# A change to a kernel

A Trainium2 kernel in raw Bass. Each change is traced through the code before it is run; then its result is given, and at the end why.

## The inputs

From the reference program:

~~~python
kernel_name = 'mk_hybrid_d2_jaxref_r8_12bae8'
~~~

The reference program's inputs, by name, type and shape:

~~~text
L0_attn_a_x: float32 [2, 512, 512]
L0_attn_a_w_q: float32 [512, 512]
L0_attn_a_w_k: float32 [512, 512]
L0_attn_a_w_v: float32 [512, 512]
L0_attn_a_w_o: float32 [512, 512]
L0_attn_b_W_in: float32 [2048, 512]
L0_attn_b_conv_w: float32 [1024, 4]
L0_attn_b_conv_b: float32 [1024]
L0_attn_b_W_x: float32 [64, 1024]
L0_attn_b_W_dt: float32 [1024, 32]
L0_attn_b_b_dt: float32 [1024]
L0_attn_b_A_log: float32 [1024, 16]
L0_attn_b_D: float32 [1024]
L0_attn_b_W_out: float32 [512, 1024]
L0_ffn_w_gate: float32 [1376, 512]
L0_ffn_b_gate: float32 [1376]
L0_ffn_w_up: float32 [1376, 512]
L0_ffn_b_up: float32 [1376]
L0_ffn_w_down: float32 [512, 1376]
L0_ffn_b_down: float32 [512]
L1_attn_a_wq: float32 [4096, 512]
L1_attn_a_wk: float32 [1024, 512]
L1_attn_a_wv: float32 [1024, 512]
L1_attn_a_wo: float32 [512, 4096]
L1_attn_b_w_gate: float32 [1376, 512]
L1_attn_b_w_up: float32 [1376, 512]
L1_attn_b_w_down: float32 [512, 1376]
L1_ffn_route_w: float32 [8, 512]
L1_ffn_A: float32 [8, 16, 512]
L1_ffn_Bw: float32 [8, 512, 16]
~~~

## The kernel

This version passes the check below. Parts that the changes do not touch are left out, as marked.

~~~python
from contextlib import ExitStack
import numpy as np
import concourse.bass as bass
from concourse import mybir
F32 = mybir.dt.float32
F32R = mybir.dt.float32r
I32 = mybir.dt.int32
BF16 = mybir.dt.bfloat16
ALU = mybir.AluOpType
ACT = mybir.ActivationFunctionType
AX = mybir.AxisListType
P = 128
B, L, H = 2, 512, 512
TT, HC = L // P, H // P
INTER = 1376
# ... lines 16 to 25 left out
A_VW = 32
BITS = 5
ARENA = 19300
TOPK = INTER // 2
TK_W = [512, 512, INTER - 1024]
LN_EPS, RMS_EPS = 1e-5, 1e-6
RING, RING_IN = 8, 4
HL = L // 2
QS = 8
def unit_names():
    names = [("aq", m) for m in range(HC)] + [("ak", m) for m in range(HC)]
    names += [("av", c) for c in range(HC)] + [("ao", c) for c in range(HC)]
    names += [(w, k) for k in range(FK) for w in ("fg", "fu", "fd")]
    names += [(w, i) for i in range(DT) for w in ("mx", "mg", "mo")]
    names += [("gv", i) for i in range(2 * HC)] + [("gk", g) for g in range(G_KV)]
    names += [(w, h) for h in range(G_KV * G_REP) for w in ("gq", "go")]
    names += [(w, j, c) for j in range(len(TK_W)) for w in ("tg", "tu") for c in range(HC)]
    names += [("td", k) for k in range(FK)]
    return names
UNIT_AT = {n: i for i, n in enumerate(unit_names())}
def schedule():
    s = []
    def ffn(b):
        s = []
        for k in range(FK + 1):
            s += [("fproj", b, k), ("fmul", b, k)] if k < FK else []
            s += [("fdown", b, k - 1)] if k else []
        return s
    def scan(b):
# ... lines 55 to 62 stand in the diff
            out.append(item)
            want = (n + 1) * len(c) // len(a)
            out += c[done:want]
            done = want
        return out
# ... lines 68 to 76 stand in the diff
    both = [("ln", 0), ("ln", 1)], [("lora", 0), ("lora", 1)]
    s += both[0] + both[1] + both[0] + [("topk", 0), ("topk", 1)] + both[0] + both[1]
    return s
def item_units(item):
    kind = item[0]
    if kind == "attn_qkv":
        return [("aq", m) for m in range(HC)] + [("ak", m) for m in range(HC)] + [("av", c) for c in range(HC)]
    if kind == "attn_out":
        return [("ao", c) for c in range(HC)]
    if kind == "fproj":
        return [("fg", item[2]), ("fu", item[2])]
    if kind == "fdown":
        return [("fd", item[2])]
    if kind == "mproj":
        return [("mx", i) for i in range(DT)]
    if kind == "mback":
        i = item[2]
        return ([("mg", i)] if i < DT else []) + ([("mo", i - 1)] if i else [])
    if kind == "gqa":
        out = [("gv", i) for i in range(2 * HC)] + [("gk", 0), ("gq", 0), ("gq", 1)]
        for h in range(GH):
            if h + 2 < GH:
                out.append(("gq", h + 2))
            if (h + 2) % G_REP == 0 and h + 2 < GH:
                out.append(("gk", (h + 2) // G_REP))
            if h % G_REP == 0 and h:
                out += [("go", h - G_REP + r) for r in range(G_REP)]
        return out + [("go", GH - G_REP + r) for r in range(G_REP)]
    if kind == "topk":
        return [(w, j, c) for j in range(len(TK_W)) for w in ("tg", "tu") for c in range(HC)] + [("td", k) for k in range(FK)]
    return []
def attention_banks():
    banks, n = {}, 0
    for g in range(-A_LEAD, A_HEADS):
        for r in range(TT):
            if g + A_LEAD < A_HEADS:
                banks[g + A_LEAD, r] = n % 2
                n += 1
            if r == 1 and turns_maxima(g):
                banks["maxima", (g + 1) // 2] = n % 2
                n += 1
    return banks
def turns_maxima(g):
    return g % 2 == 1 and 0 <= (g + 1) // 2 < A_HEADS // 2
def columns(widths):
    at, out = 0, {}
    for name, w in widths:
        out[name] = (at, at + w)
        at += w
    return out, at
CONST, CONST_W = columns([("ident", P), ("mask", P), ("key_scale", P), ("cos", L), ("sin", L), ("rev", E)])
SMALL, SMALL_W = columns([("b_gate", FK), ("b_up", FK), ("conv_w", DT * K_CONV), ("conv_b", DT), ("b_dt", DT), ("D", DT),
                          ("A_log", DT * N_ST), ("W_x", DT * 64), ("W_dt", D_IN), ("route_A", HC * (E * R_LORA + E)), ("Bw", H)])
SEMS = """const_in small_in bdown_in x_in x_out unit_in_0 unit_in_1 unit_in_2 unit_in_3
unit_hi unit_split unit_used consts_ready eps_set negA_exp dve_step act_step x_added
ln_stat ln_sqrt ln_rows ln_turned ln_hi ln_lo
a_proj a_hi a_lo a_stack_out_0 a_stack_out_1 a_stack_in_0 a_stack_in_1 a_stack_in_2 a_v a_v_kept a_ones
a_scores a_max a_max_split a_max_turned a_max_rows a_max_in_0 a_max_in_1 a_scores_T a_exp a_values a_quad_kept a_quad_turned a_normed o_turned o_hi o_lo a_out
f_gate f_up f_gated f_mul f_split f_acc
m_proj m_pad_zero m_pad m_conv m_silu m_ssm m_ssm_kept m_rms_in m_rms_sqrt m_rows m_turned m_rows_kept m_bc_out m_bc_in_0 m_bc_in_1
m_dt_pre m_dt_exp m_dt_ln m_dt_clip m_dt_sub m_dtx m_dA m_u m_h m_hc m_y m_y_kept
# ... lines 138 to 144 stand in the diff
    total, done = 0, {}
    for it in items:
        n = per.get(it[0], 0)
        if it[0] == "fdown" and it[2] == FK - 1 or it[0] == "mback" and it[2] == DT:
            n = TT
        total += n
        done[it[1]] = total if n else done.get(it[1], 0)
    return done
def hybrid_layers(nc, x_d, units_d, const_d, small_d, bdown_d, out_d):
    items = schedule()
    order = [u for it in items for u in item_units(it)]
    down_units = [u for u, name in enumerate(order) if name[0] in ("fd", "mo", "td")]
    row_done = added_by_row(items)
    first_unit, n = [], 0
    for it in items:
        first_unit.append(n)
        n += len(item_units(it))
    with ExitStack() as ctx:
        def sb(name, shape, dt=F32):
            return ctx.enter_context(nc.sbuf_tensor(name, shape, dt))
        s = {n: ctx.enter_context(nc.semaphore(n)) for n in SEMS}
        unit_in = [s["unit_in_0"], s["unit_in_1"], s["unit_in_2"], s["unit_in_3"]]
        stack_in = [s["a_stack_in_0"], s["a_stack_in_1"], s["a_stack_in_2"]]
        bc_in = [s["m_bc_in_0"], s["m_bc_in_1"]]
        max_in = [s["a_max_in_0"], s["a_max_in_1"]]
        stack_out = [s["a_stack_out_0"], s["a_stack_out_1"]]
        const = sb("const_sb", [P, CONST_W])
# ... lines 172 to 179 left out
        x = sb("x_sb", [P, B, TT, H])
        hT_hi = sb("hT_hi", [P, B, HC, L], F32R)
        hT_lo = sb("hT_lo", [P, B, HC, L], F32R)
# ... lines 183 to 190 left out
        f_hi = sb("f_hi", [P, 2, 512], F32R)
        f_lo = sb("f_lo", [P, 2, 512], F32R)
# ... lines 193 to 232 left out
        g_k_hi, g_k_lo = f_hi, f_lo
# ... lines 234 to 243 left out
        k_s, k_u, k_abs = cut("k", TT * INTER, TT), cut("k", TT * INTER, TT), cut("k", TT * INTER, TT)
        k_eq = cut("k", INTER)
        k_junk = cut("k", INTER, 2, BF16)
        k_sign = k_eq[:, :].bitcast(BF16)
        k_sum, k_low, k_high = cut("k", 2), cut("k", 1, 1, I32), cut("k", 1, 1, I32)
        k_cnt, k_drop = cut("k", TT), cut("k", TT)
        k_t, k_cand, k_ok = cut("k", TT, 1, I32), cut("k", TT, 1, I32), cut("k", TT, 1, I32)
# ... lines 251 to 256 left out
        ps = ctx.enter_context(nc.psum_tensor("ps", [P, 8, 512], F32))
# ... lines 258 to 266 left out
        def counting(eng, step=None):
            made, seen, uses = {}, {}, {}
            def did(ins, sem=None):
                sem = step if sem is None else sem
                ins.then_inc(sem, 1)
                made[sem.name] = made.get(sem.name, 0) + 1
                eng.wait_ge(sem, made[sem.name])
            def go(ins, sem=None):
                sem = step if sem is None else sem
                ins.then_inc(sem, 1)
                made[sem.name] = made.get(sem.name, 0) + 1
            def own(sem, back):
                if made.get(sem.name, 0) > back:
                    eng.wait_ge(sem, made[sem.name] - back)
            def need(sem, k=1):
                seen[sem.name] = seen.get(sem.name, 0) + k
                eng.wait_ge(sem, seen[sem.name])
# ... lines 284 to 293 left out
            return dict(did=did, go=go, own=own, need=need, reuse=reuse, f_reuse=f_reuse, skip_f=skip_f)
        block = ctx.enter_context(nc.Block())
        @block.sync
        def _(sp):
# ... lines 298 to 315 left out
            for n, it in enumerate(items):
                nxt = first_unit[n] + len(item_units(it))
                b = it[1]
                if it[0] == "attn_qkv":
                    load_units(first_unit[n] + 2 * HC)
# ... lines 321 to 323 left out
                                c["need"](sem)
# ... lines 325 to 329 left out
                elif it[0] == "attn_heads":
# ... lines 331 to 348 left out
                elif it[0] == "mturn":
# ... lines 350 to 354 left out
                elif it[0] == "scan" and it[2:] in ((0, DT - 1, 1), (1, 0, 0)):
                    load_units(first_unit[n] + RING_IN)
                    left = it[4] * QS // 2
                    sp.wait_ge(s["m_u"], (2 * b + 1) * DT * N_ST // 2 - left)
                    sp.wait_ge(s["m_hc"], (2 * b + 1) * DT * N_ST // 2 - left)
                    load_bc(b, 1, 1 - it[4])
# ... lines 361 to 363 left out
            for b in range(B):
                sp.wait_ge(s["x_added"], row_done[b])
                sp.dma_start(out_d[b].rearrange("(t p) h -> p t h", p=P), x[:, b]).then_inc(s["x_out"], 16)
            sp.wait_ge(s["x_out"], 16 * B)
        @block.gpsimd
        def _(pool):
            c = counting(pool)
            need = c["need"]
            at, ropes = {"u": 0}, {"all": 0, "q": 0}
            pool.wait_ge(s["const_in"], 16)
            def split_units(upto):
                while at["u"] < min(upto, len(order)):
                    u = at["u"]
                    raw, r = w_in[:, u % RING_IN], u % RING
                    pool.wait_ge(unit_in[u % RING_IN], 16 * (u // RING_IN + 1))
                    if u >= RING:
                        pool.wait_ge(s["unit_used"], u - RING + 1)
                    c["did"](nc.gpsimd.tensor_scalar(w_hi[:, r], raw, 1.0, 1.0, ALU.mult, ALU.mult), s["unit_hi"])
                    c["did"](nc.gpsimd.tensor_tensor(w_lo[:, r], raw, w_hi[:, r].bitcast(F32), ALU.subtract), s["unit_split"])
                    at["u"] += 1
            for n, it in enumerate(items):
                if it[0] == "scan":
                    _, b, half, i, q = it
                    split_units(min(first_unit[n] + RING - 1, first_unit[n] + 4))
                    if q == 0 and i % 2 == 0:
                        c["need"](s["m_dtx"])
                    if i == 0:
                        pool.wait_ge(bc_in[q], 16 * 4 * (2 * b + half + 1))
                    for st in range(q * QS, (q + 1) * QS, 2):
                        c["reuse"]("m_u", s["m_h"], 2, 2)
# ... lines 394 to 399 stand in the diff
                        if name[0] not in ("gk", "gq"):
                            continue
                        split_units(first_unit[n] + min(k + RING - 1, len(names)))
                        need(s["g_swap"], 2)
                        sw = g_sw[:, ropes["all"] % 2]
                        c["did"](nc.gpsimd.tensor_tensor(sw, sw, col("sin"), ALU.mult), s["g_rot"])
                        ropes["all"] += 1
                        if name[0] == "gq":
                            need(s["g_q_high"])
                            r = ropes["q"] % 2
                            c["did"](nc.gpsimd.tensor_tensor(g_q_lo[:, r], g_qk[:, r], g_q_hi[:, r].bitcast(F32), ALU.subtract), s["g_q_split"])
                            ropes["q"] += 1
                    split_units(first_unit[n] + len(names))
                else:
                    split_units(first_unit[n] + len(item_units(it)))
        @block.tensor
        def _(pe):
            c = counting(pe)
            need = c["need"]
            T = nc.tensor
            drains, drained = {}, {}
            at = {"u": 0, "owed": 0, "stacks": [0, 0, 0], "maxima": [0, 0]}
            def claim(bank, sem):
                if bank in drained:
                    pe.wait_ge(*drained[bank])
                drains[sem.name] = drains.get(sem.name, 0) + 1
                drained[bank] = (sem, drains[sem.name])
                return ps[:, bank]
            def mm(out, lhsT, rhs, start, stop, sem=None):
# ... lines 429 to 431 left out
                elif at["owed"]:
# ... lines 433 to 450 left out
            def project(bank_ap, name, b, sem):
                hi, lo = unit(name)
                for k in range(HC):
                    w = slice(k * P, (k + 1) * P)
                    mm3(bank_ap, hi[:, w], lo[:, w], hT_hi[:, b, k], hT_lo[:, b, k], k == 0, k == HC - 1,
# ... lines 456 to 468 left out
            def ln(b):
                need(s["ln_rows"], TT)
                turn_tiles(xn, s["ln_turned"], s["ln_lo"])
                need(s["ln_lo"], HC)
            def attn_qkv(b):
# ... lines 474 to 476 left out
                for t in range(TT):
                    rows(claim(t, s["a_v_kept"]), [("av", k) for k in range(HC)], hT_hi[:, b], hT_lo[:, b], t, H, s["a_v"])
                release(HC)
                need(s["a_v_kept"], TT)
            def attn_heads(b):
                if b == 0:
                    need(s["a_ones"], 2 * TT + 1)
                for g in range(-A_LEAD, A_HEADS + 2):
                    for r in range(TT):
# ... lines 486 to 497 left out
                        if 0 <= g < A_HEADS:
# ... lines 499 to 501 left out
                            bank = 2 + r // 2 * 2
                            if r % 2 == 0:
                                if bank + 1 in drained:
                                    pe.wait_ge(*drained[bank + 1])
                                claim(bank, s["a_exp"])
                                drained[bank + 1] = drained[bank]
                            mm(ps[:, bank + r % 2], a_k[0:66, g % 6, w], a_q[0:66, g % 6], True, True, s["a_scores_T"] if r % 2 else None)
                        if 0 < g <= A_HEADS:
                            head = g - 1
                            bank, rows_at = 6 + head // 4 % 2, head % 4 * A_VW
                            if r % 2 == 0:
                                need(s["a_exp"])
                            if (head % 4, r) == (0, 0):
                                claim(bank, s["a_quad_kept"])
                            ins = T.matmul(ps[rows_at:rows_at + A_VW, bank], a_v[:, r, head * A_VW:(head + 1) * A_VW],
# ... lines 517 to 524 left out
            def attn_out(b):
# ... lines 526 to 528 left out
                for t in range(TT):
                    rows(claim(4 + t % 2, s["x_added"]), [("ao", k) for k in range(HC)], a_oT_hi, a_oT_lo, t, H, s["a_out"])
                release(HC)
            def down(name, k, last, split, acc, kp=P):
                need(split)
                hi, lo = unit(name)
                for t in range(TT):
                    if k == 0:
                        claim(t, s["x_added"])
                    w = slice(t * P, (t + 1) * P)
                    mm3(ps[:, t], f_hi[0:kp, k % 2, w], f_lo[0:kp, k % 2, w], hi[0:kp], lo[0:kp], k == 0, k == last,
# ... lines 540 to 546 left out
            def mproj(b):
                for i in range(DT):
                    project(claim(4 + i % 2, s["m_pad"]), ("mx", i), b, s["m_proj"])
            def mssm(b):
# ... lines 551 to 556 left out
            def mturn(b):
# ... lines 558 to 563 left out
            def scan(b, half, i, q):
                def time_steps(i):
                    o = claim(6, s["m_dt_clip"])
                    for r in range(2):
                        mm(o[:, r * HL:(r + 1) * HL], col("W_dt", (i + r) * P, (i + r + 1) * P)[0:R_DT],
                           m_ssmT[0:R_DT, half * HL:(half + 1) * HL], True, True, s["m_dt_pre"] if r else None)
                if (half, i, q) == (0, 0, 0):
                    scan_first(b)
                if (i, q) == (0, 0):
                    time_steps(0)
                if q == 0:
                    if i % 2 and i + 1 < DT:
                        time_steps(i + 1)
                    claim(7, s["m_y_kept"])
                for st in range(q * QS, (q + 1) * QS, 2):
                    need(s["m_hc"])
                    slot = st // 2 % 2 * 2
                    mm(ps[:, 7], ident, m_hc[:, slot:slot + 2].rearrange("p a t -> p (a t)"), st == 0, st == N_ST - 2, s["m_y"])
# ... lines 582 to 587 left out
            def gqa(b):
                for half in range(2):
                    for t in range(TT):
                        rows(claim(t, s["g_v_kept"]), [("gv", half * HC + k) for k in range(HC)], hT_hi[:, b], hT_lo[:, b], t, 512, s["g_v"])
                    release(HC)
                def claim_rope(bank):
                    o = claim(bank, s["g_swap"])
                    drains["g_swap"] += 1
                    drained[bank] = (s["g_swap"], drains["g_swap"])
# ... lines 597 to 601 left out
                def scores(h):
# ... lines 603 to 607 left out
                    for t in range(TT):
                        bank, at_s = g_bank[t]
                        if t:
                            o = claim(bank, s["g_exp"]) if t > 1 else ps[:, bank]
                        else:
                            o = claim(bank, s["g_exp"])
# ... lines 614 to 633 left out
                def out_rows(g, tiles):
                    if 0 in tiles:
                        need(s["g_lo"], G_REP)
                    for t in tiles:
                        o = claim(g_out_bank[t], s["x_added"])
                        for r in range(G_REP):
                            hi, lo = unit(("go", g * G_REP + r), r)
# ... lines 641 to 663 left out
            def lora(b):
                for t in range(TT):
                    o = claim(4 + t // 2, s["l_read"]) if t % 2 == 0 else ps[:, 4 + t // 2]
                    a, w = t % 2 * EW, slice(t * P, (t + 1) * P)
                    for k in range(HC):
                        mm3(o[:, a:a + EW], hT_hi[:, b, k, w], hT_lo[:, b, k, w], ra_hi[:, k * EW:(k + 1) * EW],
# ... lines 670 to 675 left out
                for t in range(TT):
                    mm(claim(t, s["x_added"]), l_whT[:, t * P:(t + 1) * P], col("Bw"), True, True, s["l_out"])
            def topk(b):
                for j, w in enumerate(TK_W):
                    for kind, sem, drain, bank in (("tg", s["k_gate"], s["k_silu"], 0), ("tu", s["k_up"], s["k_up_kept"], 4)):
                        for t in range(TT):
                            rows(claim(bank + t, drain), [(kind, j, k) for k in range(HC)], hT_hi[:, b], hT_lo[:, b], t, w, sem)
                        release(HC)
                need(s["k_masked"], TT)
                for k in range(FK + 1):
                    if k < FK:
                        kp = min(P, INTER - k * P)
                        o = claim(4 + k % 2, s["k_lo"])
                        for t in range(TT):
                            turn(o[0:kp, t * P:(t + 1) * P], k_s[:, t, k * P:k * P + kp], s["k_turned"] if t == TT - 1 else None)
                    if k:
                        down(("td", k - 1), k - 1, FK - 1, s["k_lo"], s["k_acc"], min(P, INTER - (k - 1) * P))
            stages = dict(ln=ln, attn_qkv=attn_qkv, attn_heads=attn_heads, attn_out=attn_out, fproj=fproj, fdown=fdown, mproj=mproj, mssm=mssm, mturn=mturn,
                          scan=scan, mback=mback, gqa=gqa, lora=lora, topk=topk)
# ... lines 695 to 697 left out
            for it in items:
                if it[0] in stages:
                    stages[it[0]](*it[1:])
        @block.scalar
        def _(act):
            c = counting(act, s["act_step"])
            did, go, need, reuse = c["did"], c["go"], c["need"], c["reuse"]
            A = nc.scalar.activation
            heads_done = {"a": 0, "g": 0, "swap": 0, "counts": 0}
            def ln(b):
                need(s["ln_stat"])
                did(A(sd[:, :], mv[:, :, 1], ACT.Sqrt, bias=eps[:, 0:1]), s["ln_sqrt"])
                for k in range(HC):
                    need(s["ln_turned"])
                    did(A(hT_hi[:, b, k], ps[:, k], ACT.Copy), s["ln_hi"])
# ... lines 713 to 744 left out
            def mproj(b):
# ... lines 746 to 754 left out
            def mssm(b):
                need(s["m_rms_in"])
                did(A(m_rms, m_rms, ACT.Sqrt, bias=eps[:, 1:2]), s["m_rms_sqrt"])
            def mturn(b):
                need(s["m_turned"])
                did(A(m_ssmT[0:64, :], ps[0:64, 7], ACT.Copy), s["m_rows_kept"])
            def scan(b, half, i, q):
                def time_steps(i):
                    need(s["m_dt_pre"])
                    reuse("m_e", s["m_dt_sub"])
                    for r in range(2):
                        did(A(m_e[:, r], ps[:, 6, r * HL:(r + 1) * HL], ACT.Abs, bias=col("b_dt", i + r, i + r + 1)))
                    did(A(m_e, m_e, ACT.Exp, scale=-1.0), s["m_dt_exp"])
                    did(A(m_l, m_e, ACT.Ln, bias=1.0), s["m_dt_ln"])
                if (i, q) == (0, 0):
                    time_steps(0)
                if q == 0 and i % 2 == 0:
                    need(s["m_dtx"])
                for st in range(q * QS, (q + 1) * QS):
                    reuse("m_dA", s["m_h"], 4)
                    did(A(m_dA[:, st % 4], m_dt[:, i % 4], ACT.Exp, scale=negA[:, i * N_ST + st:i * N_ST + st + 1]), s["m_dA"])
                if q == 0 and i % 2 and i + 1 < DT:
                    time_steps(i + 1)
# ... lines 778 to 782 left out
            def gqa(b):
# ... lines 784 to 787 left out
                def swap(bank):
# ... lines 789 to 792 left out
                    did(A(sw[0:64, :], ps[64:128, bank], ACT.Copy), s["g_swap"])
                    did(A(sw[64:128, :], ps[0:64, bank], ACT.Copy), s["g_swap"])
                def exp(t):
                    bank, at_s = g_bank[t]
# ... lines 797 to 800 left out
                    did(A(g_p[t], g_s0 if t == 0 else ps[:, bank, at_s:at_s + (t + 1) * P], ACT.Exp, bias=g_sh[:, t:t + 1],
# ... lines 802 to 838 left out
            def topk(b):
                lo = 0
                for w in TK_W:
                    for t in range(TT):
                        need(s["k_gate"])
                        did(A(k_s[:, t, lo:lo + w], ps[:, t, 0:w], ACT.Silu), s["k_silu"])
                        did(A(k_abs[:, t, lo:lo + w], k_s[:, t, lo:lo + w], ACT.Abs), s["k_abs"])
                    lo += w
                first = heads_done["counts"]
                def one_bit(counts, cands):
                    act.wait_ge(s["k_cand"], cands + 1)
                    for r in range(2):
                        A(k_sign[:, r * INTER:(r + 1) * INTER], k_abs[:, 2 + r], ACT.Sign, bias=k_cand.bitcast(F32)[:, 2 + r:3 + r], scale=-1.0,
                          accum_out=k_sum[:, r:r + 1]).then_inc(s["k_count"], 1)
                    act.wait_ge(s["k_count"], counts + 2)
                one_bit(first, first // 2)
                with act.Fori(0, 30 // BITS) as r:
                    for j in range(BITS):
                        one_bit(r * (2 * BITS) + (first + 2 + 2 * j), r * BITS + (first // 2 + 1 + j))
                heads_done["counts"] += 62
                for k in range(FK):
                    kp = min(P, INTER - k * P)
                    need(s["k_turned"])
                    c["f_reuse"]()
                    did(A(f_hi[0:kp, k % 2], ps[0:kp, 4 + k % 2], ACT.Copy), s["k_hi"])
            stages = dict(ln=ln, attn_qkv=attn_qkv, attn_heads=attn_heads, attn_out=attn_out, fmul=fmul, mproj=mproj, mssm=mssm, mturn=mturn,
                          scan=scan, mback=mback, gqa=gqa, lora=lora, topk=topk)
            act.wait_ge(s["small_in"], 16)
            act.wait_ge(s["eps_set"], 2)
            did(A(negA[:, :], col("A_log"), ACT.Exp), s["negA_exp"])
            act.wait_ge(s["consts_ready"], 1)
            for it in items:
                if it[0] == "fmul" or it[0] == "mback" and it[2] < DT:
                    c["skip_f"]()
                if it[0] in stages:
                    stages[it[0]](*it[1:])
        @block.vector
        def _(dve):
            c = counting(dve, s["dve_step"])
            did, go, need, reuse = c["did"], c["go"], c["need"], c["reuse"]
            V = nc.vector
            done = {"a": 0, "g": 0, "bits": 0, "cands": 0, "swap": 0}
            own, held = c["own"], []
            def split(hi, lo, src, sem):
# ... lines 883 to 889 stand in the diff
                own(s["dve_step"], 0)
                for t in range(TT - 1):
                    go(V.bn_aggr(mv[:, t], stat[:, t]))
                did(V.bn_aggr(mv[:, TT - 1], stat[:, TT - 1]), s["ln_stat"])
                need(s["ln_sqrt"])
                did(V.reciprocal(sd[:, :], sd[:, :]))
                for t in range(TT):
# ... lines 897 to 903 stand in the diff
                    for t in range(TT):
                        did(V.memset(heads[:, t, :, A_DK:A_DK + 1], 1.0), s["a_ones"])
                        did(V.memset(heads[:, t, :, A_DK + 1:A_VW], 0.0), s["a_ones"])
                for m in range(2 * HC):
                    need(s["a_hi"])
                    reuse(f"a_lo{m % 2}", stack_out[m % 2], 1, 4 * 16)
                    did(V.tensor_tensor(a_lo[:, m % 2], ps[:, 4 + m % 2], a_hi[:, m % 2].bitcast(F32), ALU.subtract), s["a_lo"])
            def attn_heads(b):
                if b == 0:
                    did(V.memset(a_k[64:66, :, :].bitcast(F32), 1.0), s["a_ones"])
                for g in range(-A_LEAD, A_HEADS + 3):
                    n = g + A_LEAD
                    for r in range(TT):
                        if n < A_HEADS:
                            need(s["a_scores"])
                            if n % 2 == 0 and r == 0:
                                own(s["a_max_split"], 0)
                            k = n % 2 * TT + r
                            go(V.reduce_max(a_max[:, n // 2 % 2, k:k + 1], ps[:, a_bank[n, r]], AX.X), s["a_max"])
                        if r == 0 and g > 4 and g % 4 == 1:
                            quad = (g - 5) // 4
                            dve.wait_ge(s["a_values"], A_HEADS * b + g - 1)
                            reuse("a_quad", s["a_quad_turned"])
                            did(V.tensor_copy(a_quad, ps[:, 6 + quad % 2]), s["a_quad_kept"])
                        if r == 0 and g > 4 and g % 4 == 2:
                            quad = (g - 6) // 4
                            need(s["a_quad_turned"])
                            o = ps[:, 6 + quad % 2].rearrange("p (t h d) -> p t h d", t=TT, h=4)
                            did(V.reciprocal(a_inv.rearrange("p (t h) -> p t h", t=TT), o[:, :, :, A_DK]))
                            did(V.tensor_tensor(a_o[:, :, 64 * quad:64 * quad + 64].rearrange("p t (h d) -> p t h d", h=4), o[:, :, :, 0:A_DK],
                                                across(a_inv.rearrange("p (t h) -> p t h", t=TT), A_DK), ALU.mult), s["a_normed"])
                    if n < A_HEADS and n % 2 == 1:
                        top, hl = a_max[:, n // 2 % 2], a_max_hl[:, n // 2 % 2]
                        own(s["a_max"], 0)
                        reuse("a_max_hl", s["a_max_turned"], 2)
                        did(V.tensor_scalar(hl[:, 0:8], top, -1.0, None, ALU.mult))
                        did(V.scalar_tensor_tensor(hl[:, 8:16], top, -1.0, hl[:, 0:8].bitcast(F32), ALU.mult, ALU.subtract), s["a_max_split"])
            def attn_out(b):
                for k in range(HC):
                    need(s["o_hi"])
                    did(V.tensor_tensor(a_oT_lo[:, k], ps[:, k], a_oT_hi[:, k].bitcast(F32), ALU.subtract), s["o_lo"])
# ... lines 945 to 951 left out
            def fmul(b, k):
                if k == 0:
                    for t in range(TT):
                        did(V.tensor_tensor(x[:, b, t], x[:, b, t], bdown[:, :], ALU.add))
                need(s["f_gated"])
                need(s["f_up"])
                did(V.scalar_tensor_tensor(f_s[:, :], ps[:, 5], col("b_up", k, k + 1), f_g[:, :], ALU.add, ALU.mult), s["f_mul"])
                c["f_reuse"]()
                split(f_hi[:, k % 2], f_lo[:, k % 2], f_s[:, :], s["f_split"])
# ... lines 961 to 963 left out
            def mproj(b):
                did(V.memset(m_pad[:, :, 0:K_CONV - 1], 0.0), s["m_pad_zero"])
                for i in range(DT):
# ... lines 967 to 971 left out
                    did(V.tensor_scalar(acc, m_pad[:, i % 2, 0:L], w[0], col("conv_b", i, i + 1), ALU.mult, ALU.add))
                    for j in range(1, K_CONV):
                        did(V.scalar_tensor_tensor(acc, m_pad[:, i % 2, j:j + L], w[j], acc, ALU.mult, ALU.add),
                            s["m_conv"] if j == K_CONV - 1 else None)
            def mssm(b):
                need(s["m_ssm"])
                did(V.tensor_copy(m_ssm, ps[:, 6, 0:TT * 64].rearrange("p (t f) -> p t f", t=TT)), s["m_ssm_kept"])
                did(V.tensor_tensor(m_sq, m_ssm, m_ssm, ALU.mult))
                parts = ((0, R_DT), (R_DT, R_DT + N_ST), (R_DT + N_ST, R_DT + 2 * N_ST))
                for k, (lo, hi) in enumerate(parts):
                    ms = m_rms[:, k * TT:(k + 1) * TT]
                    did(V.reduce_sum(ms, m_sq[:, :, lo:hi], AX.X))
                    did(V.tensor_scalar(ms, ms, 1.0 / (hi - lo), None, ALU.mult), s["m_rms_in"] if k == 2 else None)
                need(s["m_rms_sqrt"])
                did(V.reciprocal(m_rms, m_rms))
                for k, (lo, hi) in enumerate(parts):
                    did(V.tensor_tensor(m_ssm[:, :, lo:hi], m_ssm[:, :, lo:hi], across(m_rms[:, k * TT:(k + 1) * TT], hi - lo),
                                        ALU.mult), s["m_rows"] if k == 2 else None)
            def scan(b, half, i, q):
                tokens = slice(half * HL, (half + 1) * HL)
                def time_steps_1(i):
                    need(s["m_dt_exp"])
                    for r in range(2):
                        go(V.tensor_scalar(m_dt[:, i % 4 + r], ps[:, 6, r * HL:(r + 1) * HL], col("b_dt", i + r, i + r + 1), 0.0,
                                           ALU.add, ALU.max), s["m_dt_clip"] if r else None)
                    did(V.tensor_scalar(m_v, m_e, 1.0, 1.0, ALU.add, ALU.subtract))
                    did(V.tensor_tensor(m_v, m_v, m_e, ALU.subtract))
                def time_steps_2(i):
                    dt = m_dt[:, i % 4:i % 4 + 2]
                    need(s["m_dt_ln"])
                    did(V.tensor_tensor(m_v, m_l, m_v, ALU.subtract), s["m_dt_sub"])
                    did(V.tensor_tensor(dt, dt, m_v, ALU.add))
                    did(V.tensor_tensor(m_dtx[:, i % 4:i % 4 + 2], dt, m_xs[:, i:i + 2, tokens], ALU.mult), s["m_dtx"])
                def skip():
# ... lines 1006 to 1008 left out
                    did(V.scalar_tensor_tensor(y, y, col("D", pi, pi + 1), ps[:, 7, 0:HL], ALU.mult, ALU.add))
                    did(V.tensor_tensor(y, y, ps[:, 7, HL:L], ALU.add), s["m_y_kept"])
                def times_c(st):
                    slot = st // 2 % 2 * 2
                    reuse("m_hc", s["m_y"], 2)
                    own(s["m_h"], 0 if st == (q + 1) * QS - 2 else 1)
                    if half == 0:
                        at = i * N_ST + st
                        go(V.tensor_copy(m_last[:, at:at + 2].unsqueeze(2), m_h[:, slot:slot + 2, HL - 1:HL]))
                    go(V.tensor_tensor(m_hc[:, slot:slot + 2], m_h[:, slot:slot + 2], m_bc[:, N_ST + st:N_ST + st + 2], ALU.mult), s["m_hc"])
# ... lines 1019 to 1021 left out
                for st in range(q * QS, (q + 1) * QS, 2):
                    slot = st // 2 % 2 * 2
                    need(s["m_u"])
                    own(s["m_hc"], 0)
                    for r in range(2):
                        need(s["m_dA"])
                        at = i * N_ST + st + r
                        go(V.tensor_tensor_scan(m_h[:, slot + r], m_dA[:, slot + r], m_u[:, slot + r],
                                                m_last[:, at:at + 1] if half else 0.0, ALU.mult, ALU.add), s["m_h"])
# ... lines 1031 to 1034 left out
                    if q == 1 and i % 2 and i + 1 < DT:
                        if st == QS:
                            time_steps_1(i + 1)
                        elif st == QS + 4:
                            time_steps_2(i + 1)
                times_c((q + 1) * QS - 2)
                own(s["m_hc"], 0)
# ... lines 1042 to 1045 left out
            def mback(b, i):
                if i < DT:
                    need(s["f_gated"])
                    did(V.tensor_tensor(f_s[:, :], m_xs[:, i], f_g[:, :], ALU.mult), s["f_mul"])
                    c["f_reuse"]()
                    split(f_hi[:, i % 2], f_lo[:, i % 2], f_s[:, :], s["f_split"])
                else:
                    add_accumulators(b, s["f_acc"])
            def gqa(b):
                def times_cos(out, bank, sem):
                    need(sem)
                    did(V.tensor_tensor(out, ps[:, bank], col("cos"), ALU.mult), s["g_cos"])
                def rope(out, part):
                    need(s["g_rot"])
                    did(V.tensor_tensor(out, part, g_sw[:, done["swap"] % 2], ALU.add), s["g_roped"])
                    done["swap"] += 1
                def rope_k(g):
# ... lines 1063 to 1065 left out
                    did(V.tensor_tensor(g_k0_lo[:, g], k0, g_k0_hi[:, g].bitcast(F32), ALU.subtract))
                    go(V.tensor_scalar(g_kk[:, 0:SYS], g_kk[:, 0:SYS], 0.5, None, ALU.mult))
                    did(V.tensor_scalar(g_kk[:, SYS:IMG], g_kk[:, SYS:IMG], 1.5, None, ALU.mult))
# ... lines 1069 to 1073 left out
                def top(t, src=None):
                    bank, at_s = g_bank[t]
                    return V.reduce_max(g_max[:, t:t + 1], ps[:, bank, at_s:at_s + (t + 1) * P] if src is None else src, AX.X)
                def shifts(t):
                    pair = slice(t, t + 2)
                    did(V.tensor_scalar(g_sh[:, pair], g_max[:, pair], -G_HD ** -0.5, None, ALU.mult), s["g_shift"])
                def norms(t):
                    need(s["g_exp"], 2)
                    did(V.reciprocal(g_inv[:, t:t + 2], g_sum[:, t:t + 2]))
                    go(V.tensor_scalar(g_p[t], g_p[t], g_inv[:, t:t + 1], None, ALU.mult), s["g_p"])
                    go(V.tensor_scalar(g_p[t + 1], g_p[t + 1], g_inv[:, t + 1:t + 2], None, ALU.mult), s["g_p"])
# ... lines 1085 to 1090 left out
                def values_low(h):
                    need(s["g_hi"])
                    did(V.tensor_tensor(g_a_lo[:, h % G_REP], ps[:, 6], g_a_hi[:, h % G_REP].bitcast(F32), ALU.subtract), s["g_lo"])
                def add(t):
# ... lines 1095 to 1101 left out
                for h in range(GH):
                    adds = h % G_REP == 1 and h > 1
                    need(s["g_scores"])
                    go(top(1))
                    did(V.tensor_tensor(g_s0, ps[:, 0, 0:P], col("key_scale"), ALU.mult))
                    did(V.tensor_tensor(g_s0, g_s0, col("mask"), ALU.add))
                    did(top(0, g_s0))
                    shifts(0)
                    if adds:
                        add(0)
                    need(s["g_scores"])
                    go(top(2))
# ... lines 1114 to 1119 left out
                    if adds:
                        add(1)
                    norms(2)
                    if adds:
                        add(2)
                        add(3)
# ... lines 1126 to 1136 left out
                for t in range(TT):
                    add(t)
            def lora(b):
# ... lines 1140 to 1145 left out
                did(V.tensor_tensor(l_rank, l_eq, col("rev").unsqueeze(1).broadcast_to([P, TT, E]), ALU.mult))
                did(V.reduce_max(l_first, l_rank, AX.X))
                did(V.tensor_tensor(l_hot, l_rank, across(l_first, E), ALU.is_equal))
                did(V.tensor_tensor(l_hot, l_hot, across(l_max, E), ALU.mult))
                for t in range(TT):
                    did(V.tensor_tensor(l_wh[:, t].rearrange("p (e r) -> p e r", e=E), l_h[:, t, 0:er].rearrange("p (e r) -> p e r", e=E),
                                        across(l_hot[:, t], R_LORA), ALU.mult), s["l_wh"] if t == TT - 1 else None)
# ... lines 1153 to 1155 left out
            def topk(b):
                lo = 0
                for w in TK_W:
                    for t in range(TT):
                        need(s["k_up"])
                        need(s["k_silu"])
                        did(V.tensor_tensor(k_u[:, t, lo:lo + w], ps[:, 4 + t, 0:w], k_s[:, t, lo:lo + w], ALU.mult), s["k_up_kept"])
                    lo += w
                need(s["k_abs"], TT * len(TK_W))
                did(V.memset(k_t, 0))
                for j in range(BITS):
                    go(V.memset(k_bit[:, j:j + 1], 1 << 30 - j))
                did(V.memset(k_ok, 0))
                cands, steps, counts = done["cands"], done["bits"], 2 * done["cands"]
                def one_bit(j, cands, steps, counts):
                    V.tensor_scalar(k_cand, k_t, k_bit[:, j:j + 1], None, ALU.bitwise_or).then_inc(s["k_cand"], 1)
                    dve.wait_ge(s["k_cand"], cands + 1)
                    for t in range(2):
                        V.tensor_scalar(k_junk[:, t], k_abs[:, t], k_cand.bitcast(F32)[:, t:t + 1], None, ALU.is_lt, ALU.add,
                                        accum_out=k_cnt[:, t:t + 1]).then_inc(s["k_bits"], 1)
                    dve.wait_ge(s["k_bits"], steps + 2)
                    V.tensor_scalar(k_ok[:, 0:2], k_cnt[:, 0:2], TOPK - 0.5, -1.0, ALU.is_lt, ALU.mult).then_inc(s["k_bits"], 1)
                    dve.wait_ge(s["k_count"], counts + 2)
                    V.tensor_scalar(k_ok[:, 2:4], k_sum, 2.0 * TOPK - INTER - 0.5, -1.0, ALU.is_lt, ALU.mult).then_inc(s["k_bits"], 1)
                    dve.wait_ge(s["k_bits"], steps + 4)
                    V.scalar_tensor_tensor(k_t, k_ok, k_bit[:, j:j + 1], k_t, ALU.bitwise_and, ALU.bitwise_or).then_inc(s["k_bits"], 1)
                    dve.wait_ge(s["k_bits"], steps + 5)
                def next_bits(shift, steps):
                    V.tensor_scalar(k_bit, k_bit, shift, None, ALU.logical_shift_right).then_inc(s["k_bits"], 1)
                    dve.wait_ge(s["k_bits"], steps + 1)
                one_bit(0, cands, steps, counts)
                next_bits(1, steps + 5)
                with dve.Fori(0, 30 // BITS) as r:
                    for j in range(BITS):
                        one_bit(j, r * BITS + (cands + 1 + j), r * (5 * BITS + 1) + (steps + 6 + 5 * j), r * (2 * BITS) + (counts + 2 + 2 * j))
                    next_bits(BITS, r * (5 * BITS + 1) + (steps + 6 + 5 * BITS))
                done["cands"] += 31
                done["bits"] += 6 + 30 // BITS * (5 * BITS + 1)
                thr = k_t.bitcast(F32)
                for t in range(2, TT):
                    th, up = thr[:, t:t + 1], k_ok[:, t:t + 1]
                    did(V.tensor_scalar(k_junk[:, 0], k_abs[:, t], th, None, ALU.is_le, ALU.add, accum_out=k_cnt[:, t:t + 1]))
                    did(V.tensor_scalar(up, k_cnt[:, t:t + 1], TOPK - 0.5, None, ALU.is_lt))
                    did(V.tensor_scalar(k_low, k_t[:, t:t + 1], 0xFFFF, None, ALU.bitwise_and))
                    did(V.tensor_scalar(k_high, k_t[:, t:t + 1], 16, None, ALU.logical_shift_right))
                    did(V.tensor_tensor(k_low, k_low, up, ALU.add))
                    did(V.tensor_scalar(up, k_low, 16, None, ALU.logical_shift_right))
                    did(V.tensor_tensor(k_high, k_high, up, ALU.add))
                    did(V.tensor_scalar(k_low, k_low, 0xFFFF, None, ALU.bitwise_and))
                    did(V.tensor_scalar(k_high, k_high, 16, None, ALU.logical_shift_left))
                    did(V.tensor_tensor(k_t[:, t:t + 1], k_high, k_low, ALU.bitwise_or))
                for t in range(TT):
                    th = thr[:, t:t + 1]
                    did(V.tensor_scalar(k_junk[:, 0], k_abs[:, t], th, None, ALU.is_lt, ALU.add, accum_out=k_cnt[:, t:t + 1]))
                    did(V.tensor_scalar(k_drop[:, t:t + 1], k_cnt[:, t:t + 1], -1.0, TOPK + 0.5, ALU.mult, ALU.add))
# ... lines 1211 to 1223 stand in the diff
            did(V.memset(eps[:, 0:1], LN_EPS), s["eps_set"])
            did(V.memset(eps[:, 1:2], RMS_EPS), s["eps_set"])
            dve.wait_ge(s["const_in"], 16)
            dve.wait_ge(s["small_in"], 16)
            dve.wait_ge(s["bdown_in"], 16)
            dve.wait_ge(s["x_in"], 32)
            did(V.tensor_copy(ident_r[:, :], ident))
            did(V.tensor_copy(mask_r[:, :], col("mask")))
            split(ra_hi[:, :], ra_lo[:, :], col("route_A"), None)
            dve.wait_ge(s["negA_exp"], 1)
            did(V.tensor_scalar(negA[:, :], negA[:, :], -1.0, None, ALU.mult), s["consts_ready"])
            for it in items:
                if it[0] in stages:
                    stages[it[0]](*it[1:])
def unit_block(name, w):
    def out_tile(m, rows):
        part = np.zeros((P, H), np.float32)
        part[:rows.shape[0]] = rows
        return part.T.reshape(HC, P, P).transpose(1, 0, 2).reshape(P, HC * P)
    def in_rows(cols):
        part = np.zeros((P, 512), np.float32)
        part[:cols.shape[1], :cols.shape[0]] = cols.T
        return part
    kind, k = name[0], name[1]
    r = slice(k * P, (k + 1) * P)
    if kind in ("aq", "ak", "fg", "fu", "mx", "gq", "gk"):
        src = w[dict(aq="L0_attn_a_w_q", ak="L0_attn_a_w_k", fg="L0_ffn_w_gate", fu="L0_ffn_w_up", mx="L0_attn_b_W_in",
# ... lines 1251 to 1254 left out
    if kind in ("av", "ao", "fd", "mo", "go", "td"):
        src = w[dict(av="L0_attn_a_w_v", ao="L0_attn_a_w_o", fd="L0_ffn_w_down", mo="L0_attn_b_W_out", go="L1_attn_a_wo",
# ... lines 1257 to 1263 left out
    return in_rows(src[k * 512:k * 512 + TK_W[k], c])
# ... lines 1265 to 1318 left out
~~~

## The check

Each version is built for the chip and then run in the instruction-level simulator with its race detector on. The run must end, and the outputs must be finite and agree with the reference within bounds. A version can fail by a data race, a semaphore race, a deadlock, NaN or inf, wrong values, a read of memory that it has not written, or a refusal by the build. The simulator fills memory that was never written with NaN and refuses most reads of bytes that still belong to an earlier tile. The race detector takes semaphore waits and drains, with what follows from them, as order. Queue order serves between TensorE's matmuls and transposes, except in the row-tile case below; on another engine it does not order a compute instruction's write after an earlier compute instruction's read, whatever the distance. It also counts as data races, when nothing orders them, two engines on one PSUM bank and 32-partition quadrant, reads included; two matmuls from different row tiles of one tiling mode into one bank and quadrant; and two Pool instructions in which different Q7 cores both read or both write the same 16 partitions, the cores being counted from each operand's start partition. A wait on an engine's compute instruction covers its earlier compute instructions. Most reads of SBUF or PSUM bytes last written under another tensor's name are refused, padding included.

## Change 1, to the kernel above

~~~diff
--- before.py
+++ after.py
@@ -55,8 +55,8 @@
         return [("scan", b, half, i, q) for half in range(2) for i in range(DT) for q in range(N_ST // QS)]
     def back(b):
         return [("mback", b, i) for i in range(DT + 1)]
-    def front(b, c):
-        return [("mproj", b), ("mssm", b)] + c[:3] + [("mturn", b)] + c[3:]
+    def front(b):
+        return [("mproj", b), ("mssm", b), ("mturn", b)]
     def mix(a, c):
         out, done = [], 0
         for n, item in enumerate(a):
@@ -68,9 +68,9 @@
     s += [("ln", 0), ("attn_qkv", 0), ("ln", 1), ("attn_heads", 0), ("attn_out", 0)]
     s += [("attn_qkv", 1), ("ln", 0), ("attn_heads", 1), ("attn_out", 1)]
     s += ffn(0)[:1] + [("ln", 1)] + ffn(0)[1:]
-    s += ffn(1)[:1] + [("ln", 0)] + ffn(1)[1:2] + front(0, ffn(1)[2:8]) + mix(scan(0), ffn(1)[8:])
+    s += ffn(1)[:1] + [("ln", 0)] + ffn(1)[1:2] + front(0) + mix(scan(0), ffn(1)[2:])
     s += back(0)[:1] + [("ln", 1)] + back(0)[1:]
-    s += [("ln", 0)] + front(1, ffn(0)[:6]) + mix(scan(1), ffn(0)[6:])
+    s += front(1) + [("ln", 0)] + mix(scan(1), ffn(0))
     s += back(1)[:1] + [("ln", 0)] + back(1)[1:]
     s += [("ln", 1)] + ffn(1) + [("ln", 1)]
     s += [("gqa", 0), ("gqa", 1)]
@@ -138,7 +138,7 @@
 g_v g_v_kept g_k g_q g_swap g_cos g_rot g_roped g_q_high g_k_split g_q_split g_scores g_shift g_exp g_p g_turned g_pT_act g_pT_dve
 g_values g_hi g_lo g_out
 l_h l_read l_wh l_turned l_kept l_out
-k_bits k_cand k_count k_gate k_up k_silu k_up_kept k_abs k_masked k_turned k_hi k_lo k_acc
+k_bits k_cand k_count k_mask k_gate k_up k_silu k_up_kept k_abs k_masked k_turned k_hi k_lo k_acc
 """.split()
 def added_by_row(items):
     per = dict(attn_out=TT, gqa=TT * G_KV, lora=TT, topk=TT)
@@ -394,6 +394,12 @@
                         slot = st // 2 % 2 * 2
                         c["did"](nc.gpsimd.tensor_tensor(m_u[:, slot:slot + 2], m_dtx[:, i % 4].unsqueeze(1).broadcast_to([P, 2, HL]),
                                                       m_bc[:, st:st + 2], ALU.mult), s["m_u"])
+                elif it[0] == "topk":
+                    split_units(first_unit[n] + 2 * len(TK_W) * HC)
+                    for t in range(TT):
+                        need(s["k_mask"])
+                        c["did"](nc.gpsimd.tensor_tensor(k_s[:, t], k_u[:, t], k_abs[:, t], ALU.mult), s["k_masked"])
+                    split_units(first_unit[n] + len(item_units(it)))
                 elif it[0] == "gqa":
                     names = item_units(it)
                     for k, name in enumerate(names):
@@ -883,7 +889,7 @@
                 did(V.tensor_copy(hi, src))
                 did(V.tensor_tensor(lo, src, hi.bitcast(F32), ALU.subtract), sem)
             def add_rows(b, t, bank):
-                did(V.tensor_tensor(x[:, b, t], x[:, b, t], ps[:, bank], ALU.add), s["x_added"])
+                go(V.tensor_tensor(x[:, b, t], x[:, b, t], ps[:, bank], ALU.add), s["x_added"])
             def ln(b):
                 for t in range(TT):
                     go(V.bn_stats(stat[:, t], x[:, b, t]))
@@ -897,7 +903,7 @@
                     go(V.tensor_scalar(xn[:, t], x[:, b, t], mv[:, t, 0:1], sd[:, t:t + 1], ALU.subtract, ALU.mult), s["ln_rows"])
                 for k in range(HC):
                     need(s["ln_hi"])
-                    did(V.tensor_tensor(hT_lo[:, b, k], ps[:, k], hT_hi[:, b, k].bitcast(F32), ALU.subtract), s["ln_lo"])
+                    go(V.tensor_tensor(hT_lo[:, b, k], ps[:, k], hT_hi[:, b, k].bitcast(F32), ALU.subtract), s["ln_lo"])
             def attn_qkv(b):
                 if b == 0:
                     heads = a_v.rearrange("p t (h d) -> p t h d", h=A_HEADS)
@@ -1211,13 +1217,12 @@
                     did(V.tensor_scalar(k_eq, k_abs[:, t], th, None, ALU.is_equal))
                     did(V.tensor_tensor_scan(k_s[:, t], k_eq, k_eq, 0.0, ALU.add, ALU.max))
                     did(V.scalar_tensor_tensor(k_eq, k_s[:, t], k_drop[:, t:t + 1], k_eq, ALU.is_gt, ALU.mult))
-                    did(V.scalar_tensor_tensor(k_eq, k_abs[:, t], th, k_eq, ALU.is_gt, ALU.add))
-                    did(V.tensor_tensor(k_s[:, t], k_u[:, t], k_eq, ALU.mult), s["k_masked"])
+                    did(V.scalar_tensor_tensor(k_abs[:, t], k_abs[:, t], th, k_eq, ALU.is_gt, ALU.add), s["k_mask"])
                 for k in range(FK):
                     kp = min(P, INTER - k * P)
                     need(s["k_hi"])
                     c["f_reuse"]()
-                    did(V.tensor_tensor(f_lo[0:kp, k % 2], ps[0:kp, 4 + k % 2], f_hi[0:kp, k % 2].bitcast(F32), ALU.subtract), s["k_lo"])
+                    go(V.tensor_tensor(f_lo[0:kp, k % 2], ps[0:kp, 4 + k % 2], f_hi[0:kp, k % 2].bitcast(F32), ALU.subtract), s["k_lo"])
                 add_accumulators(b, s["k_acc"])
             stages = dict(ln=ln, attn_qkv=attn_qkv, attn_heads=attn_heads, attn_out=attn_out, fmul=fmul, fdown=fdown, mproj=mproj, mssm=mssm,
                           scan=scan, mback=mback, gqa=gqa, lora=lora, topk=topk)
~~~

### Trace

1. The hunks, in order.
 - `front(b)` loses its `c` argument and lists `mproj`, `mssm`, `mturn` back to back.
 - The main schedule: `mix(scan(0), ffn(1)[2:])`; `front(1)` now precedes `("ln", 0)`; `mix(scan(1), ffn(0))`.
 - SEMS gains `k_mask`.
 - Pool gets a `topk` branch: it writes `k_s[:, t]` from `k_u` and `k_abs`, waits on `k_mask`, increments `k_masked`, and splits units in two parts.
 - `add_rows`: `did` becomes `go` on `x_added`; it touches `x[:, b, t]` and a PSUM bank.
 - `ln`: `did` becomes `go` on the `hT_lo` write, `ln_lo`.
 - DVE `topk`: the mask is written into `k_abs[:, t]` with `k_mask`; the product is removed.
 - DVE `topk`: the `f_lo` write, `k_lo`, becomes `go`.

2. Schedule of ffn against scan. `mix` emits one scan item, then `c[done:want]` with `want = (n + 1) * len(c) // len(a)`. At the last n, `want` equals len(c), so no ffn item is lost. `ffn(1)[:1]`, `[1:2]` and `[2:]` together cover ffn(1) once. `ffn(0)` in the second mix is whole, and its `fproj` needs `hT[:, 0]`, which `("ln", 0)` writes just before the mix. `front(1)` reads `hT[:, 1]` from the `("ln", 1)` inside `back(0)`. Each value is available.

3. Banks and units under the new order. `mproj` claims 4 and 5, `ln` works on 0..3, `fdown` on 0..3, the scan on 6 and 7. Every printed user goes through `claim`, which waits for the last drain recorded for the bank, so a reorder changes the counts consistently, since all engines walk the same `items`. `order` is derived from the same list. In the scan, Pool splits to `first_unit[n] + 4`, inside the ring of 8, and slot u waits for `unit_used` of u-7, whose release comes from items already passed. No cycle shows in the printed lines.

4. Pool `topk`. Are the first units enough for PE? `2 * len(TK_W) * HC` = 2*3*4 = 24 units, exactly the tg/tu units. PE consumes these before `need(s["k_masked"], TT)`, DVE reaches the mask after its gate/up work, and only then does Pool split the `td` units. PE wants `("td", 0)` after `k_masked`. Pool's 24 splits wait only on `unit_used` releases from tg/tu groups. No circular wait is found.

5. Pool's operands. `k_s`, `k_u` and `k_abs` are SBUF, legal for GpSimd, with the same partitions, so each core stays on its own 16. `need(s["k_mask"])` at t = 0..3 waits for 1..4 (5..8 for row 1). Each increment is on the `k_abs[:, t]` write, so `k_abs` is complete, and DVE's earlier read of `k_s[:, t]` (the `is_gt` against `k_drop`) is covered by the same wait. `k_u` was finished under `did` long before. In `topk(1)`, ACT rewrites `k_s` and `k_abs` after `k_gate`, which PE raises after `k_masked`; that orders the rewrite after Pool. `k_abs` as both input and output is elementwise at equal addresses. The mask value itself is the old `k_eq`. This closes.

6. `hT_lo` under `go`. PE reads after `need(s["ln_lo"], HC)`. DVE never reads `hT_lo` in the printed code; a later rewrite of the same row follows other waited DVE work. Bank reuse goes through `claim` and `ln_lo`. Closes.

7. `f_lo` under `go` in `topk`. The read is by PE after `down`'s `need(split)` on `k_lo`. The slot k % 2 is rewritten after `c["f_reuse"]()`, whose body is left out but is unchanged. DVE does not read `f_lo`. Closes as far as printed.

8. `x` under `go`. The old line waited for each add to complete; `go` only increments. Cross-engine readers still use counts: the output DMA waits `x_added >= row_done[b]`, and PE's claims wait for `x_added`. The question is DVE's own next read. `ln(b)` starts with
 `go(V.bn_stats(stat[:, t], x[:, b, t]))` for t = 0..3, and the first wait, `own(s["dve_step"], 0)`, comes after all four. Whatever ordering exists has to come from something between the adds and these reads.

9. Which `ln` items directly follow adds into the same row? DVE's stage table has `fmul` and `fdown` but no `fproj`, so `fproj` puts nothing on DVE.
 - `attn_out(0)` → `attn_qkv(1)` → `ln(0)`: `attn_qkv` issues `did` on `a_lo`, which covers the adds.
 - `attn_out(1)` → `fproj(0, 0)` → `ln(1)`: nothing on DVE in between. The adds write `x[:, 1, 0..3]`, and `bn_stats` reads those same bytes.
 - `fdown(0, FK-1)` → `fproj(1, 0)` → `ln(0)`: again nothing in between, same row 0.
 - `back(0)` end → `front(1)` → `ln(0)`: `mproj` issues `did`, so this is covered. This is the one place the reorder separates.
 - final `ffn(1)` → `("ln", 1)`: adjacent again.

10. Could PE waits inside `attn_out(1)` cover the adds indirectly? PE does `claim(4 + t % 2, s["x_added"])`, so for t = 2 it waits for the add of t = 0, and for t = 3 the add of t = 1. If DVE needs `a_out` before each add, adds 0 and 1 are known complete when add 3 issues. Adds 2 and 3 have no later wait: `bn_stats` of t = 2 and t = 3 then follow with nothing between. For `fdown`, banks 0..3 are all claimed before accumulation, so even the four adds have no feedback.

11. Does the engine's own order serve? The Trainium skill's VectorE page states that the DRAIN after each op does not make a same-engine read-after-write safe: the semaphore is what gives visibility in general. That page also reports that one intervening DVE op removed the stale read in its measurement, but the check counts waits and drains as order, and bn_stats t = 3 has only unwaited instructions before it. The printed code behaves accordingly elsewhere: `own(s["a_max"], 0)` before reading `a_max`, and `own(s["dve_step"], 0)` between `bn_stats` and `bn_aggr`.

12. What is unseen: the rest of `attn_out` and `add_accumulators` (lines 945 to 951), and DVE `fdown`. A trailing `own(s["x_added"], 0)` there would close it. The diff does not touch those lines, and with the old `did` such a wait would have been redundant. The printed lines give no order.

13. Weighing. The schedule, Pool mask, `hT_lo` and `f_lo` places close. The first fault met is the unwaited add into `x[:, 1, 2..3]` followed by `bn_stats` in `ln(1)` after `attn_out(1)`. The absence of a wait holds on every schedule, and it recurs after `ffn(0)`. The forecast is a data race on `x`, with the remaining doubt in the left-out lines.

Verdict before the run: it fails with a data race (chance of passing: 14 in 100).

### Result

The version failed with a data race.

~~~text
RaceCondition: Single-core race (core 0)
READ(x_sb) without proper synchronization with prior op WRITE(x_sb) which is DVE instruction #466, but this READ is only synchronized with DVE instructions through #465.
Prior Instruction I-24749 : DVE TensorTensor wait:S[a_out]>=7 out=[dt.float32@x_sb_set+3072:[[4096, 128], [1, 512]]] in=[dt.float32@x_sb_set+3072:[[4096, 128], [1, 512]], dt.float32@ps_set+2048:[[4096, 128], [1, 512]]] op=AluOpType.add  update:S[x_added]++1
Current Instruction I-24754 : DVE BNStats out=[dt.float32@stat_set+12:[[24, 128], [1, 6]]] in=[dt.float32@x_sb_set+3072:[[4096, 128], [1, 512]]]  update:S[dve_step]++1
~~~

## Trying a fix

Steps 9 and 10 found this: x_sb_set+3072 is row 1, t = 2, added after S[a_out]>=7 and read by ln(1) as stat_set+12, while only #465 is covered. A wait for every x_added before bn_stats serves all the listed ln places and leaves the adds under go.

~~~diff
--- before.py
+++ after.py
@@ -892,4 +892,5 @@
                 go(V.tensor_tensor(x[:, b, t], x[:, b, t], ps[:, bank], ALU.add), s["x_added"])
             def ln(b):
+                own(s["x_added"], 0)
                 for t in range(TT):
                     go(V.bn_stats(stat[:, t], x[:, b, t]))
~~~

The wait counts DVE's own adds already issued, so it adds no deadlock, and it is skipped while none exist. It covers the x reads of every ln; each fmul at k = 0 follows an ln that waited. The remaining risk is a fault hidden behind this early one: left-out arena sharing or loads under the new order of mturn and ln(0), or the Pool mask. The printed lines show none, so passing is likelier than not. Chance of passing: 77 in 100.

The patched version passed the check.

The run confirms that `own(s["x_added"], 0)` supplies the missing order; the patched version was not run on a chip. It cures the fault. The wait stands once before the four `bn_stats`, so it gives up only overlap between `ln`'s first reads and adds still in flight, whichever row they write. Every hunk of the change stays, but none was tested alone, so the new order and the Pool mask are not proven separately.

## Why change 1 failed

The deciding rule, from the Trainium skill's VectorE page and the message, is that queue order does not make a same-engine read-after-write safe. Before the change, `did` in `add_rows` waited after each add, so every `ln` found its row complete. Chip harm is unclear (not run): the page reports stale reads between consecutive ops, and one intervening op removed them, while here the t = 3 add and two `bn_stats` stand between.

The trace in hindsight. The forecast was right. Steps 8 to 10 decided it: no wait after the adds, `attn_out(1)` next to `ln(1)` on the Vector queue, and PE's claims covering adds 0 and 1 only. One sentence of step 4 is false, without effect on the verdict: Pool's 24 splits do not wait only on releases from tg/tu groups, since each also waits on `unit_in`, and the first eight (`u - RING + 1` with a ring of 8) wait on `unit_used` from units of earlier items. Step 3's sentence that every printed user goes through `claim` is too wide, also without effect: in `attn_heads` bank `bank + 1` is not claimed, and PE waits on `drained[bank + 1]` itself. Step 9's list omits one adjacent place, `back(1)` ending just before `("ln", 1)`; the wait in `ln` covers it as well as the listed ones. Step 12 left open an unseen closing wait in `attn_out`; the result settles that none orders the t = 2 add. Step 7 rested on the left-out body of `f_reuse`; the patched version keeps that edit and passed, so the check found no fault there.

To carry over. When a Vector write loses its completion wait, find the next Vector instruction that reads those bytes, across stage boundaries too, and check that a drain or a wait that covers the write lies between: for example a wait on the write's own semaphore, or on the completion of a later Vector instruction, as the `did` in `attn_qkv` gives. Waits by other engines may cover only the earlier writes, as PE's bank claims did here.
